# A change to a kernel

A Trainium2 kernel in raw Bass. Each change is traced through the code before it is run; then its result is given, and at the end why.

## The inputs

The reference program's inputs, by name, type and shape:

~~~text
x: float32 [12500, 16]
src: int32 [400000]
dst: int32 [400000]
edge_attr_8: float32 [400000, 8]
node_vec1: float32 [12500, 1]
L0_gnn_W1: float32 [16, 96]
L0_gnn_a_src1: float32 [3, 32]
L0_gnn_a_dst1: float32 [3, 32]
L0_gnn_b1: float32 [96]
L0_gnn_W2: float32 [96, 32]
L0_gnn_a_src2: float32 [1, 32]
L0_gnn_a_dst2: float32 [1, 32]
L0_gnn_b2: float32 [32]
L0_gnn_Wf: float32 [32, 16]
L0_gnn_bf: float32 [16]
L1_gnn_W1: float32 [16, 32]
L1_gnn_b1: float32 [32]
L1_gnn_gamma: float32 [32]
L1_gnn_beta: float32 [32]
L1_gnn_W2: float32 [32, 16]
L1_gnn_b2: float32 [16]
L2_gnn_W1: float32 [64, 32]
L2_gnn_b1: float32 [64]
L2_gnn_W2: float32 [16, 64]
L2_gnn_b2: float32 [16]
L3_gnn_W_msg_tp: float32 [16, 8, 16]
L3_gnn_W_msg_lin: float32 [16, 16]
L3_gnn_W_upd_tp: float32 [16, 16, 16]
L3_gnn_W_upd_lin: float32 [16, 16]
~~~

## The kernel

This version passes the check below. Parts that the changes do not touch are left out, as marked.

~~~python
import numpy as np
import concourse.bass as bass
from concourse import mybir
from contextlib import ExitStack
F32 = mybir.dt.float32
BF16 = mybir.dt.bfloat16
F16 = mybir.dt.float16
I32 = mybir.dt.int32
ALU = mybir.AluOpType
ACT = mybir.ActivationFunctionType
AX = mybir.AxisListType
P = 128
N, E = 12500, 400000
LANE = E // P
CH = 125
NCH = LANE // CH
PAIRS = NCH // 2
GRP = 5
NG = CH // GRP
DG = 4
DC = DG * GRP
SG = NG - DG
SC = SG * GRP
# ... lines 24 to 33 left out
PCH = CH - PC
# ... lines 35 to 42 left out
class Chain:
    def __init__(self, eng, sem):
        self.eng, self.sem, self.n, self.base, self.starts = eng, sem, 0, [], []
# ... lines 46 to 56 left out
    def leave(self, count, per):
        assert self.n - self.starts[-1] == per, (self.n - self.starts[-1], per)
        self.n = self.starts.pop() + count * per
# ... lines 60 to 75 left out
class Ctx:
    def __init__(self, nc, stack):
        self.nc, self.stack, self.count = nc, stack, 0
# ... lines 79 to 82 left out
    def sem(self, name):
        sem = self.stack.enter_context(self.nc.semaphore(name))
        self.stack.callback(self.nc.sync.sem_clear, sem)
        return sem
    def pool_dma_sem(self, name):
        sem = self.stack.enter_context(self.nc.semaphore(name))
# ... lines 89 to 95 left out
def node_linear(k, name, src, w, out, K, M):
    groups = NT // GRP
    with ExitStack() as st:
        c = Ctx(k.nc, st)
        stage = [c.sb(f"{name}_stage{b}", [P, GRP, K]) for b in range(2)]
# ... lines 101 to 103 left out
        staged, transposed, copied, product, evacuated = (
            c.sem(name + s) for s in ("_staged", "_transposed", "_copied", "_product", "_evacuated"))
        with k.nc.Block() as block:
            @block.vector
            def _(v):
                def stage_group(n, b, first=False):
                    if not first:
                        v.wait_ge(transposed, n - 1)
                    v.tensor_copy(stage[b][:, :, :], src[:, cols(n, GRP), :]).then_inc(staged, 1)
# ... lines 113 to 134 left out
            def _(pe):
                def transpose(n, b):
                    pe.wait_ge(staged, n + 1)
                    pe.nop(nofuse=True)
                    for g in range(GRP):
                        mm = pe.transpose(pT[b][:, g * P:(g + 1) * P], stage[b][:, g, :], k.ident[:, :])
                    mm.then_inc(transposed, 1)
                def multiply(n, b, first=False):
                    pe.wait_ge(copied, n + 1)
                    if not first:
# ... lines 145 to 207 left out
def store_nodes(k, name, parts, table):
    with ExitStack() as st:
        c = Ctx(k.nc, st)
        stored = c.sem(name + "_stored")
        with k.nc.Block() as block:
            @block.sync
            def _(s):
                at = 0
                view = table[0:NP, :].rearrange("(t p) f -> p t f", p=P)
# ... lines 217 to 228 left out
def lane_carries(k, name, last, F, order, op, scans):
    with ExitStack() as st:
# ... lines 231 to 237 left out
        got, sent = c.pool_dma_sem(name + "_got"), c.pool_dma_sem(name + "_sent")
        buf, table = k.lanes[0:P, 0:F], k.carried[0:P + 1, 0:F]
        scanned = 2 if op == ALU.add else 3
        with k.nc.Block() as block:
            @block.vector
            def _(v):
# ... lines 244 to 252 left out
                v.wait_ge(got, 16)
                ch(v.tensor_tensor(ends[:, :], ends[:, :], carried[:, :], op))
            @block.gpsimd
            def _(g):
                g.indirect_dma_start(out=ends[:, :], out_offset=None, in_=scans[0:E, :],
                                     in_offset=bass.IndirectOffsetOnAxis(ap=order["mend_from"][:, 0:1], axis=0)
                                     ).then_inc(got, 16)
# ... lines 260 to 265 left out
            def _(s):
                with k.nc.allow_non_contiguous_dma("transpose of a small tile"):
# ... lines 268 to 272 left out
                    s.dma_start(table[0:P, :].rearrange("p f -> f p"), T[:, :]).then_inc(shifted, 16)
                    s.wait_ge(shifted, 16)
                    s.dma_start(carried[1:P, :], table[0:P - 1, :]).then_inc(back, 16)
def mend_tables(k, name, order, first_id):
    tab = k.dram(name + "_tab", [NP, 3])
    with ExitStack() as st:
# ... lines 279 to 281 left out
        to = c.sb(name + "_to", [P, 1])
# ... lines 283 to 289 left out
        got, step = c.pool_dma_sem(name + "_got"), c.sem(name + "_step")
        with k.nc.Block() as block:
            @block.gpsimd
            def _(g):
                g.indirect_dma_start(out=row[:, :], out_offset=None, in_=tab,
                                     in_offset=bass.IndirectOffsetOnAxis(ap=first_id[:, 0:1], axis=0)
                                     ).then_inc(got, 16)
            @block.vector
            def _(v):
                ch = Chain(v, step)
                v.wait_ge(got, 16)
# ... lines 301 to 308 left out
def extract(k, name, scans, order, out, F, op):
    with ExitStack() as st:
# ... lines 311 to 313 left out
        staged, joined = ([c.sem(f"{name}_{s}{b}") for b in range(2)] for s in ("staged", "joined"))
        got = [c.pool_dma_sem(f"{name}_got{b}") for b in range(2)]
        shape = [P, XT, F]
        with k.nc.Block() as block:
            @block.gpsimd
            def _(g):
                def step(i, b, j):
                    g.wait_ge(joined[b], j + 1)
                    g.tensor_copy(si[b][:, :], order["end"][:, cols(i, XT)]).then_inc(staged[b], 1)
                    g.wait_ge(staged[b], j + 1)
                    g.nop(nofuse=True)
                    for t in range(XT):
                        g.indirect_dma_start(out=gs[b][:, t, :], out_offset=None, in_=scans[0:E, :],
                                             in_offset=bass.IndirectOffsetOnAxis(ap=si[b][:, t:t + 1], axis=0)
                                             ).then_inc(got[b], 16)
                with g.Fori(0, NT // XT // 2) as j:
                    step(2 * j, 0, j)
                    step(2 * j + 1, 1, j)
            @block.vector
            def _(v):
                for b in range(2):
                    v.sem_inc(joined[b], 1)
                def step(i, b, j):
                    v.wait_ge(got[b], (j + 1) * (16 * XT))
                    if op == ALU.add:
                        v.tensor_tensor(out[:, cols(i, XT), :], gs[b][:, :, :],
                                        bc(order["some"][:, cols(i, XT)], shape, 2), ALU.mult).then_inc(joined[b], 1)
                    else:
                        v.tensor_tensor(out[:, cols(i, XT), :], gs[b][:, :, :],
                                        bc(order["none_neg"][:, cols(i, XT)], shape, 2), ALU.add).then_inc(joined[b], 1)
                with v.Fori(0, NT // XT // 2) as j:
                    step(2 * j, 0, j)
                    step(2 * j + 1, 1, j)
def spread(k, name, values, F, table, first):
    view = table_view(k, F, E + NP)
    with ExitStack() as st:
        c = Ctx(k.nc, st)
        si = c.sb(name + "_si", [P, XT], I32)
        sv = c.sb(name + "_sv", [P, XT, F])
        staged = c.sem(name + "_staged")
        sent, got = c.pool_dma_sem(name + "_sent"), c.pool_dma_sem(name + "_got")
        with k.nc.Block() as block:
            @block.gpsimd
            def _(g):
                with g.Fori(0, NT // XT) as i:
                    g.tensor_copy(si[:, :], k.by_dst["begin"][:, cols(i, XT)]).then_inc(staged, 1)
                    g.tensor_copy(sv[:, :, :], values[:, cols(i, XT), :]).then_inc(staged, 1)
                    g.wait_ge(staged, 2 * i + 2)
                    g.nop(nofuse=True)
                    for t in range(XT):
                        g.indirect_dma_start(out=view, in_=sv[:, t, :], in_offset=None,
                                             out_offset=bass.IndirectOffsetOnAxis(ap=si[:, t:t + 1], axis=0)
                                             ).then_inc(sent, 16)
                    g.wait_ge(sent, (i + 1) * (16 * XT))
                    g.nop(nofuse=True)
                g.indirect_dma_start(out=first, out_offset=None, in_=table,
                                     in_offset=bass.IndirectOffsetOnAxis(ap=k.first_dst[:, 0:1], axis=0)
                                     ).then_inc(got, 16)
                g.wait_ge(got, 16)
def table_view(k, F, n):
    return k.spread_buf[0:n * F].rearrange("(r f) -> r f", f=F)
def gather_column_loop(g, k, i, j, b, table, G, stage, staged, freed, credit, got, index, count=CH):
    g.wait_ge(freed[b], (j + 1) * credit)
    g.tensor_copy(stage[b][:, 0:count], index[:, bass.ds(i * CH, count)]).then_inc(staged[b], 1)
    g.wait_ge(staged[b], j + 1)
    g.nop(nofuse=True)
    for t in range(count):
        g.indirect_dma_start(out=G[b][:, t, :], out_offset=None, in_=table,
                             in_offset=bass.IndirectOffsetOnAxis(ap=stage[b][:, t:t + 1], axis=0)
                             ).then_inc(got[b], 16)
def setup(k, x, src, dst):
    c = k
    with ExitStack() as st:
        t = Ctx(k.nc, st)
        iota_i = t.sb("iota_i", [P, P], I32)
        part_i = t.sb("part_i", [P, 1], I32)
        part_one = t.sb("part_one", [P, P])
        lane_first = t.sb("lane_first", [P, 1], I32)
        loaded, made, step, whole_out = (t.sem(s) for s in ("su_loaded", "su_made", "su_step", "su_whole"))
        xclear = t.sem("su_xclear")
        with k.nc.Block() as block:
            @block.sync
            def _(s):
                s.dma_start(c.dst_i[:, :], dst.rearrange("(p c) -> p c", p=P)).then_inc(loaded, 16)
                s.dma_start(c.src_i[:, :], src.rearrange("(p c) -> p c", p=P)).then_inc(loaded, 16)
                s.wait_ge(xclear, 2)
                with k.nc.allow_non_contiguous_dma("one value of each lane"):
                    s.dma_start(lane_first[1:P, :],
                                dst.rearrange("(p c) -> p c", p=P)[0:P - 1, LANE - 1:LANE]).then_inc(loaded, 16)
                    s.dma_start(c.first_dst[:, :],
                                dst.rearrange("(p c) -> p c", p=P)[:, 0:1]).then_inc(loaded, 16)
                s.dma_start(c.x[:, 0:FULL, :],
                            x[0:FULL * P, :].rearrange("(t p) f -> p t f", p=P)).then_inc(loaded, 16)
                s.dma_start(c.x[0:REST, FULL, :], x[FULL * P:N, :]).then_inc(loaded, 16)
                s.wait_ge(made, 1)
                s.dma_start(c.by_dst["whole_row"].rearrange("a p -> p a"), c.whole[:, :]).then_inc(whole_out, 16)
                s.wait_ge(whole_out, 16)
            @block.gpsimd
            def _(g):
                g.iota(iota_i[:, :], pattern=[[1, P]], base=0, channel_multiplier=0).then_inc(step, 1)
                g.iota(part_i[:, :], pattern=[[0, 1]], base=0, channel_multiplier=1).then_inc(step, 1)
            @block.vector
            def _(v):
                v.memset(lane_first[:, :], -1).then_inc(xclear, 1)
                v.memset(c.x[:, FULL:NT, :], 0.0).then_inc(xclear, 1)
                v.wait_ge(step, 2)
                ch = Chain(v, step)
                ch.n = 2
                ch(v.tensor_copy(c.iota[:, :], iota_i[:, :]))
                ch(v.tensor_copy(c.part[:, :], part_i[:, :]))
                ch(v.tensor_scalar(c.ident[:, :], c.iota[:, :], c.part[:, 0:1], None, ALU.is_equal))
                ch(v.tensor_scalar(c.before[:, :], c.iota[:, :], c.part[:, 0:1], None, ALU.is_gt))
                ch(v.memset(c.ones[:, :], 1.0))
                ch(v.tensor_copy(c.ident_b[:, :], c.ident[:, :]))
                ch(v.tensor_scalar(c.ident128_b[:, :], c.ident[:, :], float(P), None, ALU.mult))
                ch(v.memset(c.earlier[:, 0:(GRP - 1) * P], 1.0))
                ch(v.tensor_scalar(c.earlier[:, (GRP - 1) * P:], c.iota[:, :], c.part[:, 0:1], None, ALU.is_lt))
# ... lines 431 to 438 left out
SPREAD_F = 17
# ... lines 440 to 442 left out
def digits(k, name, src_i, lo, hi):
    with ExitStack() as st:
        t = Ctx(k.nc, st).sb(name + "_t", [P, LANE], I32)
        def body(v, ch):
            ch(v.tensor_scalar(t[:, :], src_i[:, :], P - 1, None, ALU.bitwise_and))
            ch(v.tensor_copy(lo[:, :], t[:, :]))
            ch(v.tensor_scalar(t[:, :], src_i[:, :], 7, None, ALU.logical_shift_right))
# ... lines 450 to 491 left out
                                       ALU.is_ge))
                    ch(v.tensor_reduce(lane[:, :], ge[:, :, :], axis=AX.X, op=ALU.add))
                ch(v.tensor_copy(order["end_lane"][:, :], le[:, :]))
                ch(v.tensor_tensor(order["cross"][:, :], le[:, :], ls[:, :], ALU.is_gt))
                ch(v.tensor_tensor(order["cross"][:, :], order["cross"][:, :], order["some"][:, :], ALU.mult))
                v.wait_ge(iotad, 1)
                ch(v.tensor_copy(idf[:, :], idx[:, :]))
                ch(v.tensor_tensor(endf[:, :], start[:, :], idf[:, :], ALU.subtract))
                ch(v.tensor_tensor(endf[:, :], endf[:, :], order["some"][:, :], ALU.mult))
                ch(v.tensor_tensor(endf[:, :], endf[:, :], idf[:, :], ALU.add))
                ch(v.tensor_copy(order["begin"][:, :], endf[:, :]))
def new_order(k, name):
    o = {}
    for f in ("start", "some", "none_neg", "cross", "count"):
        o[f] = k.sb(f"{name}_{f}", [P, NT])
    for f in ("end", "end_lane", "begin"):
        o[f] = k.sb(f"{name}_{f}", [P, NT], I32)
    for f in ("mend_from", "mend_to"):
        o[f] = k.sb(f"{name}_{f}", [P, 1], I32)
    o["whole_row"] = k.dram(f"{name}_whole_row", [1, P])
    return o
def scan_chunk(v, ch, data, keep, carry, F, op=ALU.mult, op1=ALU.add, at=0):
    for f in range(F):
        ch.loose(v.tensor_tensor_scan(data[:, :, at + f], keep, data[:, :, at + f], carry[:, f:f + 1], op, op1))
    ch.wait()
    ch(v.tensor_copy(carry[:, 0:F], data[:, CH - 1, at:at + F]))
def histogram_steps():
    size = 4 * GRP
    steps = [(at, min(size, DC - at), True) for at in range(0, DC, size)] + [(at, min(size, CH - at), False) for at in range(DC, CH, size)]
    return steps, max(n for _, n, _ in steps)
def histograms(k, c, name):
    digits_of = ((k.dst_lo, k.dst_hi), (k.src_lo, k.src_hi))
    counts = (k.by_dst["count"], k.by_src["count"], k.src_direct)
    steps, most = histogram_steps()
    made = [sum(4 * -(-n // GRP) for _, n, _ in steps[0:q + 1]) for q in range(len(steps))]
    oh_lo = [[c.sb(f"{name}_oh_lo{o}{b}", [P, most, P], BF16) for b in range(2)] for o in range(2)]
    oh_hi = [[c.sb(f"{name}_oh_hi{o}{b}", [P, most, NT], BF16) for b in range(2)] for o in range(2)]
    acc = [c.ps(f"{name}_acc{o}", [P, 512]) for o in range(3)]
    cleared, ready, used, counted, zero_made, zeroed = (
        c.sem(name + s) for s in ("_cleared", "_ready", "_used", "_counted", "_zero_made", "_zeroed"))
    zeros = c.sb(name + "_zeros", [P, SPREAD_PIECE])
    def scalar(a):
        a.wait_ge(zero_made, 1)
        flat = k.spread_buf[:].rearrange("(r p f) -> r p f", p=P, f=SPREAD_PIECE)
        for r in range(SPREAD_PIECES):
            a.dma_start(flat[r], zeros[:, :]).then_inc(zeroed, 16)
        a.wait_ge(zeroed, 16 * SPREAD_PIECES)
    def vector_first(v):
# ... lines 540 to 552 stand in the diff
                v.tensor_tensor(oh_hi[o][b][:, part, :], bc(hi[:, at], [P, m, NT], 2),
                                bc(k.iota[:, 0:NT], [P, m, NT], 1), ALU.is_equal).then_inc(ready, 1)
    def vector_last(v):
        v.wait_ge(used, NCH * len(steps) + 2)
        for o in range(3):
            v.tensor_copy(counts[o][:, :], acc[o][:, 0:NT]).then_inc(counted, 1)
    def tensor_first(pe):
        pe.wait_ge(cleared, 1)
        for o in range(3):
            mm = pe.matmul(acc[o][:, 0:NT], oh_lo[0][0][:, 0, :], oh_lo[0][0][:, 1, 0:NT], start=True, stop=True,
                           skip_group_check=True)
        mm.then_inc(used, 2)
    def tensor(pe, i, q, b):
        start, n, direct = steps[q]
        pe.wait_ge(ready, i * made[-1] + made[q])
        for o in range(2):
            for g in range(n):
                mm = pe.matmul(acc[2 if o and direct else o][:, 0:NT], oh_lo[o][b][:, g, :], oh_hi[o][b][:, g, :],
                               start=False, stop=True, skip_group_check=True)
        mm.then_inc(used, 1)
    return LongSteps(vector, tensor, len(steps), 0, vector_first=vector_first, vector_last=vector_last,
                     tensor_first=tensor_first, scalar=scalar)
class LongSteps:
    def __init__(self, vector, tensor, steps, chained, vector_first=None, vector_last=None, tensor_first=None,
                 scalar=None):
        none = lambda eng: None
# ... lines 579 to 587 stand in the diff
class Side:
    def __init__(self, vector, tensor, steps, ranges, vector_first=None, vector_last=None, tensor_first=None,
                 scalar=None, tensor_rows=None):
        none = lambda eng: None
        self.vector, self.tensor, self.steps, self.ranges = vector, tensor, steps, ranges
        self.groups = sum(end - start for start, end, _ in ranges)
        self.vector_first, self.vector_last = vector_first or none, vector_last or none
        self.tensor_first, self.scalar, self.tensor_rows = tensor_first or none, scalar or none, tensor_rows
def gat_gather(k, name, table, F, heads, edges, maxes, carry, side):
    FX = F - heads
    with ExitStack() as st:
        c = Ctx(k.nc, st)
        G = [c.sb(f"{name}_G{b}", [P, CH, F]) for b in range(2)]
        S = [c.sb(f"{name}_S{b}", [P, CH, heads]) for b in range(2)]
        stage = [c.sb(f"{name}_stage{b}", [P, CH], I32) for b in range(2)]
        neg = c.sb(name + "_neg", [P, CH])
        side = side(k, c, name + "h")
        staged = [c.sem(f"{name}_staged{b}") for b in range(2)]
        got = [c.pool_dma_sem(f"{name}_got{b}") for b in range(2)]
        stored = [c.sem(f"{name}_stored{b}") for b in range(2)]
        scanned, step = c.sem(name + "_scanned"), c.sem(name + "_step")
        with k.nc.Block() as block:
            @block.gpsimd
            def _(g):
                over_chunks(g, lambda i, b, j: gather_column_loop(
                    g, k, i, j, b, table, G, stage, staged, stored, 32, got, k.src_i))
            @block.vector
            def _(v):
                ch = Chain(v, step)
# ... lines 617 to 623 stand in the diff
                    for h in range(heads):
                        ch.loose(v.tensor_tensor_scan(S[b][:, :, h], neg[:, :], G[b][:, :, FX + h],
                                                      carry[:, h:h + 1], ALU.add, ALU.max))
                    ch.wait()
                    v.tensor_copy(carry[:, 0:heads], S[b][:, CH - 1, :]).then_inc(scanned, 1)
                    v.wait_ge(scanned, i + 1)
                over_chunks(v, chunk, ch, 1 + heads + side.chained)
                side.vector_last(v)
            @block.tensor
            def _(pe):
                side.tensor_first(pe)
                over_chunks(pe, lambda i, b, j: side.tensor_chunk(pe, i, b))
            @block.scalar
            def _(a):
                side.scalar(a)
            @block.sync
            def _(s):
                for b in range(2):
                    s.sem_inc(stored[b], 32)
                def chunk(i, b, j):
                    s.wait_ge(scanned, i + 1)
                    s.dma_start(edges.rearrange("p (c f) -> p c f", f=F)[:, cols(i), :],
                                G[b][:, :, :]).then_inc(stored[b], 16)
                    s.dma_start(rows(maxes)[:, cols(i), :], S[b][:, :, :]).then_inc(stored[b], 16)
                over_chunks(s, chunk)
                s.wait_ge(stored[0], 32 * (PAIRS + 2))
                s.wait_ge(stored[1], 32 * (PAIRS + 1))
def gat_weigh(k, name, F, heads, edges, scans, first, carry):
    FX = F - heads
    FO = heads * FX + heads
    with ExitStack() as st:
        c = Ctx(k.nc, st)
        G = [c.sb(f"{name}_G{b}", [P, CH, F]) for b in range(2)]
        X = [c.sb(f"{name}_X{b}", [P, CH, 2 * heads]) for b in range(2)]
        W = [c.sb(f"{name}_W{b}", [P, CH, FO]) for b in range(2)]
        begin = c.sb(name + "_begin", [P, CH])
        e1 = c.sb(name + "_e1", [P, CH, heads])
        loaded = [c.sem(f"{name}_loaded{b}") for b in range(2)]
        stored = [c.sem(f"{name}_stored{b}") for b in range(2)]
        scanned, step, logits, probs = (c.sem(name + s) for s in ("_scanned", "_step", "_logits", "_probs"))
        with k.nc.Block() as block:
            @block.sync
            def _(s):
                for b in range(2):
                    s.sem_inc(stored[b], 16)
                def load(i, b):
                    s.dma_start(G[b][:, :, :],
# ... lines 671 to 689 left out
            def _(v):
                ch = Chain(v, step)
                ch(v.memset(carry[:, 0:FO], 0.0))
                def chunk(i, b, j):
# ... lines 694 to 698 left out
                    scan_chunk(v, ch, X[b], keep, first, 2 * heads)
                    ch(v.tensor_tensor(e1[:, :, :], G[b][:, :, FX:F], X[b][:, :, 0:heads], ALU.add))
# ... lines 701 to 706 left out
                    for h in range(heads):
                        ch.loose(v.tensor_tensor(W[b][:, :, h * FX:(h + 1) * FX], G[b][:, :, 0:FX],
# ... lines 709 to 723 left out
def gcn_gather(k, name, table, values, left, scans, carry, side):
    with ExitStack() as st:
        c = Ctx(k.nc, st)
        G = [c.sb(f"{name}_G{b}", [P, CH, D]) for b in range(2)]
        stage = [c.sb(f"{name}_stage{b}", [P, PCH], I32) for b in range(2)]
        staged = [c.sem(f"{name}_staged{b}") for b in range(2)]
        got = [c.pool_dma_sem(f"{name}_got{b}") for b in range(2)]
        stored = [c.sem(f"{name}_stored{b}") for b in range(2)]
        scanned, step = c.sem(name + "_scanned"), c.sem(name + "_step")
        side = side(k, c, name + "h")
        match = Match(k, c, name + "m", left)
        with k.nc.Block() as block:
            @block.gpsimd
            def _(g):
                over_chunks(g, lambda i, b, j: gather_column_loop(
                    g, k, i, j, b, table, G, stage, staged, stored, 16, got, k.src_i, PCH))
            @block.vector
            def _(v):
# ... lines 742 to 744 left out
                side.vector_first(v)
                def chunk(i, b, j):
                    match.heat(v, i, 0)
                    v.wait_ge(stored[b], (j + 1) * 16)
                    for m in range(max(NB + 1, side.groups)):
# ... lines 750 to 753 left out
                        if m < side.groups:
                            side.vector(v, ch, i, side.ranges[0][0] + m)
                        if 1 <= m <= NB:
                            match.empty(v, G[b], i, m - 1)
                    v.wait_ge(match.emptied, (i + 1) * NB + 2)
                    v.wait_ge(got[b], (j + 1) * (16 * PCH))
                    for f in range(D):
                        ch.loose(v.tensor_tensor_scan(G[b][:, :, f], k.keep_d[:, cols(i)], G[b][:, :, f],
                                                      carry[:, f:f + 1], ALU.mult, ALU.add))
                    ch.wait()
                    v.tensor_copy(carry[:, 0:D], G[b][:, CH - 1, :]).then_inc(scanned, 1)
                    v.wait_ge(scanned, i + 1)
                over_chunks(v, chunk, ch, D + side.groups * side.steps)
                side.vector_last(v)
            @block.tensor
            def _(pe):
                match.tensor_first(pe)
                side.tensor_first(pe)
                def chunk(i, b, j):
                    for m in range(max(NB + 1, side.groups)):
                        if m < side.groups:
                            side.tensor_rows(pe, i, side.ranges[0][0] + m)
                        if m < NB:
                            match.multiply(pe, i, m)
                        if 1 <= m <= NB:
                            match.collapse(pe, i, m - 1)
                        if m < side.groups:
                            side.tensor(pe, i, side.ranges[0][0] + m, False)
                over_chunks(pe, chunk)
            @block.scalar
            def _(a):
                side.scalar(a)
            @block.sync
            def _(s):
                for b in range(2):
                    s.sem_inc(stored[b], 16)
                def chunk(i, b, more=True):
                    if more:
                        for m in range(NB):
                            match.reload(s, i, m)
                    s.wait_ge(scanned, i + 1)
                    s.dma_start(rows(scans)[:, cols(i), :], G[b][:, :, :]).then_inc(stored[b], 16)
                for m in range(NB):
                    match.load(s, 0, m)
                with s.Fori(0, PAIRS) as j:
                    chunk(2 * j, 0)
                    chunk(2 * j + 1, 1)
                chunk(NCH - 1, 0, False)
                s.wait_ge(stored[0], 16 * (PAIRS + 2))
                s.wait_ge(stored[1], 16 * (PAIRS + 1))
def count_in_group(k, c, name):
    per = 3
    steps = -(-SG // per)
    pB = [c.ps(f"{name}_pB{b}", [P, 2048]) for b in range(2)]
    junk = [c.sb(f"{name}_junk{g}", [P, (g + 1) * P]) for g in range(GRP)]
    src_f = c.sb(name + "_src_f", [P, per * GRP])
# ... lines 810 to 820 stand in the diff
                                             scalar=src_f[:, e:e + 1], in1=k.earlier[:, (GRP - 1 - g) * P:],
                                             op0=ALU.is_equal, op1=ALU.mult, accum_out=k.cnt5[:, g:g + 1])
                ch.loose(ins)
            ch.wait()
            ch(v.tensor_copy(k.rank[:, bass.ds(i * CH + DC + group * GRP, GRP)], k.cnt5[:, :]))
        v.sem_inc(used, 1)
    def tensor(pe, i, q, b):
        pe.wait_ge(used, i * steps + q + 1)
        for e in range(len(groups(q)) * GRP):
            at = bass.ds(i * CH + DC + q * per * GRP + e, 1)
            pe.matmul(pB[b][:, e * P:(e + 1) * P], k.src_lo[:, at].to_broadcast([P, P]), k.ident_b[:, :],
                      start=True, stop=False)
            mm = pe.matmul(pB[b][:, e * P:(e + 1) * P], k.src_hi[:, at].to_broadcast([P, P]), k.ident128_b[:, :],
                           start=False, stop=True)
        mm.then_inc(rowed, 1)
    return LongSteps(vector, tensor, steps, steps + SG * (GRP + 1), tensor_first=lambda pe: pe.sem_inc(used, 2))
def count_before_group(k, c, name, q0, groups, table_in):
    pB = c.ps(name + "_pB", [P, 1024])
    pT = c.ps(name + "_pT", [P, 512])
    pR = c.ps(name + "_pR", [P, 512])
    table = k.free_place
    oh_lo = c.sb(name + "_oh_lo", [P, GRP, P], BF16)
    oh_hi = c.sb(name + "_oh_hi", [P, GRP, NT], BF16)
    loT = c.sb(name + "_loT", [P, GRP, P])
    prod = c.sb(name + "_prod", [P, GRP, NT])
    r5 = c.sb(name + "_r5", [P, GRP])
    rowed, hot, hotT, looked, added, copied, ranked = (
        c.sem(name + s) for s in ("_rowed", "_hot", "_hotT", "_looked", "_added", "_copied", "_ranked"))
    def vector(v, ch, i, q):
        n = i * groups + (q - q0)
        at = bass.ds(i * CH + q * GRP, GRP)
        v.wait_ge(added, n + 1)
        v.tensor_tensor(oh_lo[:, :, :], bc(k.src_lo[:, at], [P, GRP, P], 2), bc(k.iota[:, :], [P, GRP, P], 1),
                        ALU.is_equal).then_inc(hot, 1)
        ch(v.tensor_tensor(oh_hi[:, :, :], bc(k.src_hi[:, at], [P, GRP, NT], 2),
                           bc(k.iota[:, 0:NT], [P, GRP, NT], 1), ALU.is_equal))
        v.wait_ge(rowed, n + 1)
        v.tensor_scalar(loT[:, :, :], pB[:, 0:GRP * P].rearrange("p (g q) -> p g q", g=GRP), k.part[:, 0:1], None,
                        ALU.is_equal).then_inc(hotT, 1)
        v.wait_ge(looked, n + 1)
        ch(v.tensor_tensor(prod[:, :, :], pR[:, 0:GRP * NT].rearrange("p (g t) -> p g t", g=GRP), oh_hi[:, :, :],
                           ALU.mult))
        ch(v.tensor_reduce(r5[:, :], prod[:, :, :], axis=AX.X, op=ALU.add))
        v.tensor_tensor(k.rank[:, at], r5[:, :], k.rank[:, at], ALU.add).then_inc(ranked, 1)
        v.wait_ge(ranked, n + 1)
    def tensor_first(pe):
        pe.matmul(pT[:, 0:NT], k.ident[:, :], table_in[:, :], start=True, stop=True,
# ... lines 868 to 874 left out
    def tensor(pe, i, q, direct):
# ... lines 876 to 878 left out
        for g in range(GRP):
            mm = pe.matmul(pR[:, g * NT:(g + 1) * NT], loT[:, g, :], table[:, :], start=True, stop=True)
# ... lines 881 to 885 left out
    def scalar(a):
        with a.Fori(0, NCH * groups + 1) as n:
            a.wait_ge(added, n + 1)
            a.activation(table[:, :], pT[:, 0:NT], ACT.Copy).then_inc(copied, 1)
    return Side(vector, tensor, 3, [(q0, q0 + groups, False)], tensor_first=tensor_first, scalar=scalar,
                tensor_rows=tensor_rows)
def scatter_column_loop(g, k, i, j, b, view, M, stage, staged, ready, sent, parts=1):
    g.tensor_copy(stage[b][:, :], k.rank[:, bass.ds(i * CH + DC, SC)]).then_inc(staged[b], 1)
    g.wait_ge(staged[b], j + 1)
    for t in range(SC):
        if parts == 1 and t == 0 or parts > 1 and t % GRP == 0:
            g.wait_ge(ready, i + 1 if parts == 1 else i * NG + (DG + t // GRP + 1))
            g.nop(nofuse=True)
        g.indirect_dma_start(out=view, in_=M[b][:, DC + t, :], in_offset=None,
                             out_offset=bass.IndirectOffsetOnAxis(ap=stage[b][:, t:t + 1], axis=0)
                             ).then_inc(sent[b], 16)
def match_rows(k, name):
    with ExitStack() as st:
# ... lines 904 to 909 left out
        staged, transposed, step, stored = (c.sem(name + s) for s in ("_staged", "_transposed", "_step", "_stored"))
        with k.nc.Block() as block:
            @block.tensor
            def _(pe):
                pe.wait_ge(staged, 1)
# ... lines 915 to 918 left out
            def _(v):
                ch = Chain(v, step)
                v.tensor_copy(src_f[:, :, :], k.src_i[:, :].rearrange("p (i c) -> p i c", c=CH)[:, :, PCH:CH]
                              ).then_inc(staged, 1)
# ... lines 923 to 936 left out
class Match:
    def __init__(self, k, c, name, left):
# ... lines 939 to 944 left out
        self.first = c.sb(name + "_first", [P, MJ])
# ... lines 946 to 953 left out
    def vector_first(self, v, ch, values):
        k = self.k
        ch(v.tensor_scalar(self.first[:, :], k.iota[:, 0:MJ], float(P), k.part[:, 0:1], ALU.mult, ALU.add))
# ... lines 957 to 968 left out
        v.sem_inc(self.masked, 2)
        v.sem_inc(self.emptied, 2)
    def tensor_first(self, pe):
        pe.sem_inc(self.multiplied, 2)
        pe.sem_inc(self.folded, 2)
# ... lines 974 to 982 left out
    def heat(self, v, i, m):
        v.wait_ge(self.rows_in[m], i * 32 + 32)
        v.wait_ge(self.multiplied, i * NB + m + 1)
        for j in range(MJ):
            v.tensor_scalar(self.hot[m % 2][:, j, :], self.row[:, 0, m * BE * P:(m + 1) * BE * P],
                            self.first[:, j:j + 1], None, ALU.is_equal).then_inc(self.heated, 1)
# ... lines 989 to 1015 left out
    def empty(self, v, G, i, m):
# ... lines 1017 to 1019 left out
        v.tensor_copy(G[:, PCH + m * BE:PCH + (m + 1) * BE, :],
# ... lines 1021 to 1046 left out
    def vector(self, v, k, M, i, d, b):
        m = i * DC + d
        at = bass.ds(i * CH + d, 1)
        v.wait_ge(self.added, m + 1)
        v.tensor_tensor(self.oh_lo[b][:, :], k.iota[:, :], k.src_lo[:, at].to_broadcast([P, P]),
                        ALU.is_equal).then_inc(self.made, 1)
        v.tensor_tensor(self.oh_hi[b][:, :], k.iota[:, 0:NT], k.src_hi[:, at].to_broadcast([P, NT]),
                        ALU.is_equal).then_inc(self.hot, 1)
        v.wait_ge(self.hot, m + 5)
        v.tensor_tensor(self.wide[b][:, :, :], bc(self.oh_hi[b][:, :], [P, NT, D], 2),
                        M[:, bass.ds(d, 1), 0:D].to_broadcast([P, NT, D]), ALU.mult).then_inc(self.made, 1)
# ... lines 1058 to 1068 left out
def sheaf_edges(k, name, table, scans, messages, first, carry, w1, b1, w2, b2, direct, wide):
    F = D + 1
    with ExitStack() as st:
        c = Ctx(k.nc, st)
        G = [c.sb(f"{name}_G{b}", [P, CH, F]) for b in range(2)]
# ... lines 1074 to 1076 left out
        stage = [c.sb(f"{name}_stage{b}", [P, CH], I32) for b in range(2)]
# ... lines 1078 to 1091 left out
        staged = [c.sem(f"{name}_staged{b}") for b in range(2)]
        rstaged = [c.sem(f"{name}_rstaged{b}") for b in range(2)]
        got = [c.pool_dma_sem(f"{name}_got{b}") for b in range(2)]
# ... lines 1095 to 1098 left out
        stored = c.sem(name + "_stored")
# ... lines 1100 to 1103 left out
        with k.nc.Block() as block:
            @block.gpsimd
            def _(g):
                def gather(i, b, j):
                    gather_column_loop(g, k, i, j, b, table, G, stage, staged, free, 1, got, k.src_i)
                def scatter(i, b, j):
                    scatter_column_loop(g, k, i, j, b, messages, M, rstage, rstaged, messaged, sent)
                for b in range(2):
                    g.sem_inc(mfree[b], 1)
# ... lines 1113 to 1123 left out
            def _(v):
                for b in range(2):
                    v.sem_inc(free[b], 1)
# ... lines 1127 to 1138 left out
                def chunk(i, b, j, direct_before):
# ... lines 1140 to 1143 left out
                    scan_chunk(v, ch, X[b], keep, first, F)
                    v.wait_ge(got[b], (j + 1) * (16 * CH))
                    def pair_group(q):
                        at = bass.ds(q * GRP, GRP)
                        ch(v.tensor_copy(pair[:, :, 0, :], G[b][:, at, 0:D]))
                        v.tensor_copy(pair[:, :, 1, :], X[b][:, at, 0:D]).then_inc(paired, 1)
                    def evacuate(q):
                        v.wait_ge(vectored, i * NG + q + 1)
# ... lines 1152 to 1154 left out
                    def group_dots(q):
                        at = bass.ds(q * GRP, GRP)
                        ch.loose(v.tensor_tensor(sq[:, :, 0:2, :], V[:, at, :, :], V[:, at, :, :], ALU.mult))
                        ch.loose(v.tensor_tensor(sq[:, :, 2, :], V[:, at, 0, :], G[b][:, at, 0:D], ALU.mult))
# ... lines 1159 to 1163 left out
                    def group_step(q, half=None):
                        v.wait_ge(transposed, i * NG + q + 1)
                        pair_group(q + 1)
                        v.wait_ge(evacuated, i * NG + q)
# ... lines 1168 to 1172 left out
                    v.wait_ge(transposed, i * NG + 1)
# ... lines 1174 to 1182 left out
                    with v.Fori(DC, NG - 1) as q:
                        ch.enter(q - DC, 5)
                        group_step(q)
                        ch.leave(NG - 1 - DC, 5)
                    v.wait_ge(evacuated, i * NG + (NG - 1))
                    group_dots(NG - 2)
                    evacuate(NG - 1)
                    v.wait_ge(evacuated, (i + 1) * NG)
                    group_dots(NG - 1)
# ... lines 1192 to 1203 left out
                    v.tensor_copy(M[b][:, :, D], k.src_i[:, cols(i)]).then_inc(messaged, 1)
                    v.wait_ge(stored, (i + 1) * 16)
                    take_off(A, G[b][:, :, 0:D], 0, dots[:, :, 2])
                    reflect(A, A, 1)
                    v.tensor_tensor(O[:, :, :], A, bc(G[b][:, :, D], [P, CH, D], 2),
# ... lines 1209 to 1216 left out
                per = 2 + F + 1 + 5 * NG + 4 + 2 * (2 + 5) + 1 + D
# ... lines 1218 to 1229 left out
            def _(pe):
                def chunk(i, direct_before):
# ... lines 1232 to 1250 left out
                    def group_step(q, d=None, half=0):
                        hidden_layer(i * NG + q)
                        transpose(i * NG + q + 1)
                        if d is not None:
                            sums.tensor(pe, i - 1, d, half)
                        pe.wait_ge(copied, i * NG + q + 2)
                        vectors(i * NG + q)
                    transpose(i * NG)
# ... lines 1259 to 1262 left out
                    with pe.Fori(DC + 1, NG - 1) as q:
                        group_step(q)
                    hidden_layer(i * NG + (NG - 1))
                    pe.wait_ge(evacuated, i * NG + (NG - 1))
                    vectors(i * NG + (NG - 1))
# ... lines 1268 to 1276 left out
            def _(a):
# ... lines 1278 to 1284 left out
                def chunk(i, b, j):
                    copy(i * NG)
                    with a.Fori(0, NG - 1) as q:
                        relu(i * NG + q)
                        copy(i * NG + q + 1)
                    relu(i * NG + (NG - 1))
                over_chunks(a, chunk)
            @block.sync
            def _(s):
                s.sem_inc(stored, 16)
# ... lines 1295 to 1310 left out
def src_order_scan(k, name, messages, scans, carry, F, find_keep):
    with ExitStack() as st:
        c = Ctx(k.nc, st)
        G = [c.sb(f"{name}_G{b}", [P, SC, F]) for b in range(2)]
# ... lines 1315 to 1317 left out
        stored = [c.sem(f"{name}_stored{b}") for b in range(2)]
# ... lines 1319 to 1321 left out
        with k.nc.Block() as block:
            @block.sync
            def _(s):
                for b in range(2):
                    s.sem_inc(stored[b], 16)
# ... lines 1327 to 1330 left out
                def load(i, b):
                    s.dma_start(G[b][:, :, :], rows(messages, LS)[:, cols(i, SC), :]).then_inc(loaded[b], 16)
# ... lines 1333 to 1352 left out
            def _(v):
# ... lines 1354 to 1358 left out
                def chunk(i, b, j):
                    v.wait_ge(loaded[b], (j + 1) * 16)
                    if find_keep:
                        ids = G[b][:, :, D]
# ... lines 1363 to 1367 left out
                    for f in range(D):
                        ch.loose(v.tensor_tensor_scan(O[b][:, :, f], k.keep_s[:, cols(i, SC)], G[b][:, :, f],
# ... lines 1370 to 1376 left out
def product_edges(k, name, attr, messages, first, w, direct, wide):
    with ExitStack() as st:
# ... lines 1379 to 1397 left out
        with k.nc.Block() as block:
            @block.gpsimd
            def _(g):
                for b in range(2):
                    g.sem_inc(mfree[b], 1)
                def scatter(i, b, j):
                    scatter_column_loop(g, k, i, j, b, messages, M, rstage, rstaged, silued, sent, NG)
# ... lines 1405 to 1412 left out
            def _(v):
                ch = Chain(v, step)
                ch(v.memset(begin[:, :], 0.0))
                def chunk(i, b, j):
# ... lines 1417 to 1420 left out
                    scan_chunk(v, ch, X[b], keep, first, D)
                    def outer_products(q):
                        at = bass.ds(q * GRP, GRP)
                        v.wait_ge(transposed, i * NG + q + 1)
# ... lines 1425 to 1429 left out
                    v.wait_ge(silued, i * NG + DG)
# ... lines 1431 to 1437 left out
                    v.wait_ge(outered, (i + 1) * NG)
                    v.sem_inc(dfree, 1)
                    v.sem_inc(used, 1)
                v.sem_inc(dfree, 2)
# ... lines 1442 to 1445 left out
            def _(pe):
                pe.sem_inc(transposed, 1)
# ... lines 1448 to 1459 left out
                def chunk(i, b, j):
                    with pe.Fori(0, DG + 1) as q:
                        transpose(i * NG + q)
                        multiply(i * NG + q)
                    with pe.Fori(0, DC // 2) as m:
                        for half in range(2):
                            n = i * NG + 2 * m + (DG + 1 + half)
# ... lines 1467 to 1472 left out
            def _(a):
                def chunk(i, b, j):
# ... lines 1475 to 1477 left out
                    with a.Fori(0, NG) as q:
                        n = i * NG + q
# ... lines 1480 to 1500 left out
def program(nc, x, src, dst, attr, w, out):
    with ExitStack() as st:
        k = Ctx(nc, st)
        k.src_i = k.sb("src_i", [P, LANE], I32)
# ... lines 1505 to 1508 left out
        k.before = k.sb("before", [P, P])
# ... lines 1510 to 1520 left out
        first = k.sb("first", [P, SPREAD_F])
# ... lines 1522 to 1535 left out
        with ExitStack() as s12:
            c = Ctx(nc, s12)
            with ExitStack() as s0:
                k.dst_i = Ctx(nc, s0).sb("dst_i", [P, LANE], I32)
                setup(k, x, src, dst)
                digits(k, "ds", k.src_i, k.src_lo, k.src_hi)
            match_rows(k, "mr")
            with ExitStack() as s2:
                k.h2 = Ctx(nc, s2).sb("h2", [P, NT, C2 + 2])
                gat1(k, w, dst, carry, first, y)
                gat2(k, w, carry, first, y)
            gcn(k, w, carry, y, scan16, tab16, tab16b)
        k.keep_s = k.sb("keep_s", [P, LS])
        sheaf(k, w, carry, first, y, scan16, messages)
        product(k, w, carry, first, y, scan16, messages2, attr)
        stored = k.sem("out_stored")
# ... lines 1552 to 1570 left out
def gat1(k, w, dst, carry, first, y):
    nc = k.nc
    F = D + H1
# ... lines 1574 to 1577 left out
    with ExitStack() as st:
# ... lines 1579 to 1618 left out
        for name, order, lane_edges in (("g1o", k.by_dst, LANE), ("g1q", k.by_src, LS)):
            order_tables(k, name, order["count"], order, lane_edges)
        mend_tables(k, "g1m", k.by_dst, k.first_dst)
        gat_between(k, "g1", H1, al, sv, pself, maxes, stab, carry, first)
        gat_weigh(k, "g1w", F, H1, edges, scans, first, carry)
# ... lines 1624 to 1637 left out
def gat_between(k, name, heads, al, sv, pself, maxes, stab, carry, first):
# ... lines 1639 to 1661 left out
    spread(k, name + "p", sv, 2 * heads, stab, first[:, 0:2 * heads])
# ... lines 1663 to 1676 left out
def gat2(k, w, carry, first, y):
    nc = k.nc
    F = C2 + 1
# ... lines 1680 to 1682 left out
    with ExitStack() as st:
# ... lines 1684 to 1693 left out
        gat_between(k, "g2", 1, k.h2[:, :, C2:C2 + 2], sv, pself, maxes, stab, carry, first)
        gat_weigh(k, "g2w", F, 1, edges, scans, first, carry)
# ... lines 1696 to 1726 left out
def gcn(k, w, carry, y, scan16, tab16, tab16b):
    nc = k.nc
    HG = 32
    with ExitStack() as st:
# ... lines 1731 to 1741 left out
        vector_block(k, "cd", lambda v, ch: ch(v.tensor_scalar(
            dinv[:, :], k.by_dst["count"][:, :], 1.0, None, ALU.add)))
        root_inverse(k, "cr", dinv[:, :], dinv[:, :], 1.0)
        def aggregate(name, values, table, side):
            vector_block(k, name + "a", lambda v, ch: ch(v.tensor_tensor(
                xs[:, :, :], values, bc(dinv[:, :], [P, NT, D], 2), ALU.mult)))
            store_nodes(k, name + "b", [xs[:, :, :]], table)
            gcn_gather(k, name + "c", table, xs[:, :, :], agg, scan16, carry, side)
# ... lines 1750 to 1755 left out
        half = SG // 2 + 1
# ... lines 1757 to 1763 left out
        aggregate("c2", y[:, :, :], tab16b, lambda k, c, n: count_before_group(
            k, c, n, DG + half, SG - half, k.free_place))
# ... lines 1766 to 1813 left out
def sheaf(k, w, carry, first, y, scan16, messages):
    nc = k.nc
    tab = k.dram("tab5", [NP, D + 1])
    with ExitStack() as st:
# ... lines 1818 to 1836 left out
        def degrees(v, ch):
            ch(v.tensor_copy(xd[:, :, 0:D], k.x[:, :, :]))
            ch(v.tensor_tensor(xd[:, :, D], k.by_dst["count"][:, :], k.by_src["count"][:, :], ALU.add))
# ... lines 1840 to 1843 left out
        spread(k, "sp", xd, D + 1, tab, first[:, 0:D + 1])
        sheaf_edges(k, "se", tab, scan16, messages, first, carry,
# ... lines 1846 to 1866 left out
def product(k, w, carry, first, y, scan16, messages, attr):
# ... lines 1868 to 1871 left out
    with ExitStack() as st:
# ... lines 1873 to 1885 left out
        spread(k, "pp", k.x, D, tab, first[:, 0:D])
        product_edges(k, "pe", attr, messages, first, wm, direct, (y, agg))
# ... lines 1888 to 1943 left out
~~~

## The check

Each version is built for the chip and then run in the instruction-level simulator with its race detector on. The run must end, and the outputs must be finite and agree with the reference within bounds. A version can fail by a data race, a semaphore race, a deadlock, NaN or inf, wrong values, a read of memory that it has not written, or a refusal by the build. The simulator fills memory that was never written with NaN and refuses most reads of bytes that still belong to an earlier tile.

## Change 1, to the kernel above

~~~diff
--- before.py
+++ after.py
@@ -540,13 +540,14 @@
         v.memset(zeros[:, :], 0.0).then_inc(zero_made, 1)
         v.memset(oh_lo[0][0][:, 0:2, :], 0.0).then_inc(cleared, 1)
         v.wait_ge(cleared, 1)
-    def vector(v, ch, i, q, b):
+    def vector(v, ch, i, q, b, landed):
         start, n, _ = steps[q]
         v.wait_ge(used, i * len(steps) + q + 1)
         for first in range(0, n, GRP):
             m = min(GRP, n - first)
             part = slice(first, first + m)
             at = bass.ds(i * CH + start + first, m)
+            landed(start + first + 1)
             for o, (lo, hi) in enumerate(digits_of):
                 v.tensor_tensor(oh_lo[o][b][:, part, :], bc(lo[:, at], [P, m, P], 2),
                                 bc(k.iota[:, :], [P, m, P], 1), ALU.is_equal).then_inc(ready, 1)
@@ -579,9 +580,9 @@
         self.vector, self.tensor, self.steps, self.chained = vector, tensor, steps, chained
         self.vector_first, self.vector_last = vector_first or none, vector_last or none
         self.tensor_first, self.scalar = tensor_first or none, scalar or none
-    def vector_chunk(self, v, ch, i, b):
+    def vector_chunk(self, v, ch, i, b, landed):
         for q in range(self.steps):
-            self.vector(v, ch, i, q, (b * self.steps + q) % 2)
+            self.vector(v, ch, i, q, (b * self.steps + q) % 2, landed)
     def tensor_chunk(self, pe, i, b):
         for q in range(self.steps):
             self.tensor(pe, i, q, (b * self.steps + q) % 2)
@@ -617,7 +618,7 @@
                 ch(v.memset(carry[:, 0:heads], -BIG))
                 side.vector_first(v)
                 def chunk(i, b, j):
-                    side.vector_chunk(v, ch, i, b)
+                    side.vector_chunk(v, ch, i, b, lambda n: v.wait_ge(got[b], j * (16 * CH) + 16 * n))
                     v.wait_ge(stored[b], (j + 1) * 32)
                     ch(v.tensor_scalar(neg[:, :], k.keep_d[:, cols(i)], 1.0, BIG, ALU.subtract, ALU.mult))
                     v.wait_ge(got[b], (j + 1) * (16 * CH))
@@ -810,11 +811,12 @@
     rowed, used = c.sem(name + "_rowed"), c.sem(name + "_used")
     def groups(q):
         return range(q * per, min(SG, (q + 1) * per))
-    def vector(v, ch, i, q, b):
+    def vector(v, ch, i, q, b, landed):
         n = len(groups(q)) * GRP
         ch(v.tensor_copy(src_f[:, 0:n], k.src_i[:, bass.ds(i * CH + DC + q * per * GRP, n)]))
         v.wait_ge(rowed, i * steps + q + 1)
         for a, group in enumerate(groups(q)):
+            landed(group * CH // SG + 1)
             for g in range(GRP):
                 e = a * GRP + g
                 ins = v.scalar_tensor_tensor(out=junk[g][:, :], in0=pB[b][:, a * GRP * P:(e + 1) * P],
~~~

### Trace

1. The diff, hunk by hunk.
- `histograms.vector` takes `landed` and calls `landed(start + first + 1)` once per group of up to five columns, between `used` and the `oh_lo`/`oh_hi` writes.
- `LongSteps.vector_chunk` takes `landed` and passes it on.
- `gat_gather.chunk` supplies `lambda n: v.wait_ge(got[b], j * (16 * CH) + 16 * n)`.
- `count_in_group.vector` takes `landed` and calls `landed(group * CH // SG + 1)` per group, after the `rowed` wait.
No buffer, bank, shape or tensor index changes. The only new accesses are Vector waits on `got[0]` and `got[1]`.

2. Signatures. Do both `LongSteps` users accept the extra argument? `histograms` and `count_in_group` both return `LongSteps(vector, tensor, ...)` with the five-argument `vector` plus `landed`. `count_before_group` returns a `Side`, whose vector is called as `side.vector(v, ch, i, ...)` and is untouched. The printed calls match.

3. Targets, with CH = 125, SC = 105, DC = 20, SG = 21. Per chunk `got[b]` rises by 125 * 16 = 2000. For the histogram, `start + first` runs 0, 5, ... up to 120, so n runs 1, 6, ... 121. For the ranks, group 0 gives n = 1, group 10 gives 10*125//21 + 1 = 60, group 20 gives 119 + 1 = 120. First trip j = 0: 16 up to 1936. Middle trip j = 6: 12016 up to 13936. Last chunk 24 is slot 0 with j = 12: 24016 up to 25936. All lie below the chunk's full 2000*(j+1), so every target is reachable.

4. Can the new waits close a cycle? The gather of slot b, trip j needs `g.wait_ge(freed[b], (j + 1) * credit)`, with credit 32 on `stored[b]`. Trip 0 is met by `s.sem_inc(stored[b], 32)`. Trip 1 (chunk 2) needs the two stores of chunk 0, which need `scanned >= 1`, raised by Vector at the end of chunk 0, before Vector enters chunk 2. The gather depends on nothing Vector does inside the current chunk. PE waits on `ready` or `used` and merely runs later. No cycle.

5. Chain counts. `over_chunks(v, chunk, ch, 1 + heads + side.chained)` counts Chain increments. `landed` is a bare `wait_ge` and adds none; `steps + SG * (GRP + 1)` still agrees with one copy per step plus five compares and one copy per group.

6. Data. Does anything read `G[b]` earlier because of these waits? The histogram reads `lo`, `hi` and `k.iota`; the rank code reads `pB`, `src_f` and `k.earlier`. `G` is first read in the scan, after the kept `v.wait_ge(got[b], (j + 1) * (16 * CH))`. Memory ordering is only tightened, and values are unaffected.

7. What meets an intermediate target? The producer is `for t in range(count): g.indirect_dma_start(...).then_inc(got[b], 16)`: 125 indirect DMAs back to back on one semaphore, with no wait between them. At target 16 in chunk 0, up to 125 DMAs may be in flight. The Trainium skill's DMA page states that a DMA's 16 counts come from engines that finish independently, and that with two DMAs in flight on one semaphore a wait for the earlier one's total may be met by the later one's early completions. So `wait_ge(got[0], 16)` has no definite set of increments behind it: part of column 0 and part of column 1 can make 16.

8. Did the earlier code have this shape on a Pool DMA semaphore? Its printed waits are full drains: `(j + 1) * (16 * CH)`, `(j + 1) * (16 * PCH)`, `(j + 1) * (16 * XT)`, `(i + 1) * (16 * XT)`, and single DMAs at 16. `Match` keeps separate semaphores `rows_in[m]`. A full drain is unambiguous, because the next trip's gathers are held by `stored[b]` behind the scan. The new targets are the first printed ones that stop inside a batch.

9. Could one queue's order rescue it? The skill says nothing orders DMAs across the 16 engines. The body of `pool_dma_sem` is left out, and no printed line serializes the gathers.

10. Weighing. Deadlock, counts, space and data all close. What remains is the first `landed(1)` in chunk 0: a wait that different DMAs' increments can meet, on every build, though its meaning is only pacing. A detector that treats the Pool queue as in order would let it through. The forecast is a semaphore race on `got[b]`.

Verdict before the run: it fails with a semaphore race (chance of passing: 35 in 100).

### Result

The version failed with a semaphore race.

~~~text
SemaphoreRace: DVE (I-33182) waits for semaphore $129 g1g_got0 >= 16, which can be met by Pool (I-581) (incremented it to 16) and also by Pool (I-629) (incremented it to 272): on hardware the wait may pass after either.
~~~

## Trying a fix

Steps 7 and 10 already found this: the DVE wait for `$129 g1g_got0 >= 16` is `landed(1)` in chunk 0, and the Pool gathers that bring the count to 16 and to 272 are in flight together. One repair uses waits that count complete, separately held batches, so each slot gets one semaphore per 25 columns.

~~~diff
--- before.py
+++ after.py
@@ -373,5 +373,5 @@
 def table_view(k, F, n):
     return k.spread_buf[0:n * F].rearrange("(r f) -> r f", f=F)
-def gather_column_loop(g, k, i, j, b, table, G, stage, staged, freed, credit, got, index, count=CH):
+def gather_column_loop(g, k, i, j, b, table, G, stage, staged, freed, credit, got, index, count=CH, part=None):
     g.wait_ge(freed[b], (j + 1) * credit)
     g.tensor_copy(stage[b][:, 0:count], index[:, bass.ds(i * CH, count)]).then_inc(staged[b], 1)
@@ -381,5 +381,5 @@
         g.indirect_dma_start(out=G[b][:, t, :], out_offset=None, in_=table,
                              in_offset=bass.IndirectOffsetOnAxis(ap=stage[b][:, t:t + 1], axis=0)
-                             ).then_inc(got[b], 16)
+                             ).then_inc(got[b][t // part] if part else got[b], 16)
 def setup(k, x, src, dst):
     c = k
@@ -605,5 +605,6 @@
         side = side(k, c, name + "h")
         staged = [c.sem(f"{name}_staged{b}") for b in range(2)]
-        got = [c.pool_dma_sem(f"{name}_got{b}") for b in range(2)]
+        part = CH // GRP
+        got = [[c.pool_dma_sem(f"{name}_got{b}{p}") for p in range(GRP)] for b in range(2)]
         stored = [c.sem(f"{name}_stored{b}") for b in range(2)]
         scanned, step = c.sem(name + "_scanned"), c.sem(name + "_step")
@@ -612,5 +613,5 @@
             def _(g):
                 over_chunks(g, lambda i, b, j: gather_column_loop(
-                    g, k, i, j, b, table, G, stage, staged, stored, 32, got, k.src_i))
+                    g, k, i, j, b, table, G, stage, staged, stored, 32, got, k.src_i, CH, part))
             @block.vector
             def _(v):
@@ -619,8 +620,12 @@
                 side.vector_first(v)
                 def chunk(i, b, j):
-                    side.vector_chunk(v, ch, i, b, lambda n: v.wait_ge(got[b], j * (16 * CH) + 16 * n))
+                    def landed(n):
+                        if n // part:
+                            v.wait_ge(got[b][n // part - 1], (j + 1) * (16 * part))
+                    side.vector_chunk(v, ch, i, b, landed)
                     v.wait_ge(stored[b], (j + 1) * 32)
                     ch(v.tensor_scalar(neg[:, :], k.keep_d[:, cols(i)], 1.0, BIG, ALU.subtract, ALU.mult))
-                    v.wait_ge(got[b], (j + 1) * (16 * CH))
+                    for p in range(GRP):
+                        v.wait_ge(got[b][p], (j + 1) * (16 * part))
                     for h in range(heads):
                         ch.loose(v.tensor_tensor_scan(S[b][:, :, h], neg[:, :], G[b][:, :, FX + h],
~~~

Each semaphore gains 25 * 16 = 400 per trip, and every Vector wait asks for all of it. The slot's next gathers follow `stored[b]`, hence the scan and these waits, so no later increment can compete. All five parts are awaited before `G[b]` is read. Pacing remains, rounded down to 25 columns. The risk is eight more Pool DMA semaphores, with the body of `pool_dma_sem` and the total in use not printed; passing seems likely. Chance of passing: 86 in 100.

The patched version passed the check.

The pass confirms that waits on whole 25-column batches satisfy the check; it was not run on a chip. The patch cures the fault, since each early target now counts all the increments raised so far on its semaphore. It gives up fine pacing: `landed(n)` waits for nothing below n = 25, and from n = 25 on for a count rounded down to a multiple of 25. The eight added semaphores fitted.

## Why change 1 failed

The rule comes from the message, and the Trainium skill's DMA page agrees: engines finish independently, so DMAs in flight on one semaphore can fill a partial count together. Before the change, the full target `(j + 1) * (16 * CH)` counted every gather of the trip, and `stored[b]` held the next trip's gathers behind the scan.

On a chip the early wait could pass at an uncertain moment, but no read of the side work depends on it, so values would stand: only the checker objects.

The trace in hindsight. The forecast was right. Step 7 decided it. The pacing half of step 10 agrees with step 6, where no read of `G[b]` moves ahead of the full wait. Recounted, the targets and values of n in step 3 hold. The result answers the doubt of steps 9 and 10 for these two DMAs: the detector does not let Pool issue order settle which of them meets the wait. Step 9 remained open on the left-out body of `pool_dma_sem`, and step 8 covers printed waits only. The patched version keeps the early waits but gives each a whole batch, which is what step 8 saw in the earlier code.

To carry over. When a wait is added on a semaphore that a batch of DMAs raises, check whether its target stops inside the batch: several DMAs in flight can meet it, even where the target counts exact multiples of 16 and the wait only paces work. Such a target is safe only where the increments that it does not count are ordered after the wait or after the increments that it counts.
